# A change to a kernel

A Trainium2 kernel in Tile for eight cores. Each change is traced through the code before it is run; then its result is given, and at the end why.

## The inputs

From the reference program:

~~~python
kernel_name = 'mk_vit_tower_d1_tok_img1024_r4_9b05f6'
~~~

The reference program's inputs, by name, type and shape, before any split over the cores:

~~~text
x: bfloat16 [32, 3, 96, 96]
L0_tok_W: bfloat16 [256, 768]
L0_tok_b: bfloat16 [256]
L0_tok_cls_token: bfloat16 [1, 1, 256]
L0_tok_pos_embedding: bfloat16 [1, 37, 256]
L0_attn_Wq: bfloat16 [256, 256]
L0_attn_bq: bfloat16 [256]
L0_attn_Wk: bfloat16 [256, 256]
L0_attn_bk: bfloat16 [256]
L0_attn_Wv: bfloat16 [256, 256]
L0_attn_bv: bfloat16 [256]
L0_attn_Wo: bfloat16 [256, 256]
L0_attn_bo: bfloat16 [256]
L0_attn_gamma: bfloat16 [256]
L0_attn_beta: bfloat16 [256]
L0_ffn_switch_w: bfloat16 [256, 8]
L0_ffn_switch_b: bfloat16 [8]
L0_ffn_w1: bfloat16 [8, 256, 1024]
L0_ffn_b1: bfloat16 [8, 1024]
L0_ffn_w2: bfloat16 [8, 1024, 256]
L0_ffn_b2: bfloat16 [8, 256]
~~~

## The kernel

This version passes the check below.

~~~python
import contextlib
import numpy as np
from concourse import mybir
import concourse.bass as bass
from concourse.libnrt import PhysicalAddress, get_dma_mask_from_physical, logical_to_physical_core_id
BF = mybir.dt.bfloat16
F16 = mybir.dt.float16
F32 = mybir.dt.float32
AL = mybir.AluOpType
AF = mybir.ActivationFunctionType
AX = mybir.AxisListType
NEG = -1e30
CAP = 64
LIM = 64
def input_shard_spec():
    return {"x": (("core_a", "core_b", "hbm"), None, None, None)}
def _consts():
    import ml_dtypes
    cols = {}
    parts = []
    off = 0
    def add(name, a):
        nonlocal off
        full = np.zeros((128, a.shape[1]), np.float32)
        full[: a.shape[0]] = a
        cols[name] = (off, 128, a.shape[1])
        parts.append(full)
        off += a.shape[1]
    p = np.arange(128)
    sel = np.zeros((128, 128))
    for c in range(128):
        t = c % 64
        if t < 37:
            sel[t, c] = 1
            sel[37, c] = 1 if t > 0 else 0
            sel[38, c] = 1 if t == 0 else 0
        else:
            sel[39, c] = 1
    add("sel", sel)
    t = np.arange(37)
    mask = np.zeros((40, 37))
    mask[:37] = np.where(t[None, :] > t[:, None], NEG, 0.0)
    mask[39] = 1.0
    add("mask", mask)
    pads = [q for q in range(128) if q % 64 >= 37]
    negI = np.where((p[:, None] % 64) == t[None, :], -1.0, 0.0)
    blk = ((p[:, None] // 64) == (p[None, :] // 64)) * ((p[:, None] % 64) < 37) * 1.0
    for q, k in zip(pads, range(1, 37)):
        negI[q] = np.where(k > t, NEG, 0.0)
        blk[q] = (p % 64) == k
    add("negI", negI)
    add("blk", blk)
    add("hmask", ((p[:, None] // 16) == np.arange(8)[None, :]) * 1.0)
    add("iota8", np.where((p[:, None] % 64) < 37, np.arange(8)[None, :], -1.0))
    add("tri", (p[:, None] < p[None, :]) * 1.0)
    add("off8", np.tile(np.arange(8)[None, :] * 256.0, (128, 1)))
    add("offr", np.stack([np.arange(8) * 256.0, np.ones(8)]))
    return np.concatenate(parts, 1).astype(ml_dtypes.bfloat16), cols
def kernel(tc, ins, outs):
    nc = tc.nc
    out = outs[0]
    x = ins["x"]
    carr, cidx = _consts()
    cdram = nc.inline_tensor(carr, name="kconsts")
    NS = 8 * CAP
    with contextlib.ExitStack() as st:
        sb = st.enter_context(tc.sbuf_pool(name="sb", bufs=1))
        ps = st.enter_context(tc.psum_pool(name="ps", bufs=7))
        fps = st.enter_context(tc.psum_pool(name="fps", bufs=1))
        def pst(shape, dt=F32):
            n = int(np.prod(shape[1:]))
            t = ps.tile([128, 2048 // (4 if dt == F32 else 2)], dt, name="bank", tag="bank")
            v = t[:, 0:n]
            if len(shape) == 3:
                v = v.rearrange("p (a b) -> p a b", b=shape[2])
            elif len(shape) == 4:
                v = v.rearrange("p (a b c) -> p a b c", b=shape[2], c=shape[3])
            return v
        xa = sb.tile([72, 1536], BF, name="xa")
        nc.sync.dma_start(out=xa[:], in_=x.rearrange("b c (hp ph) w -> (b c hp) (ph w)", ph=16))
        wT = sb.tile([128, 6, 256], BF, name="wT")
        nc.scalar.dma_start_transpose(out=wT[:], in_=ins["L0_tok_W"][:, :])
        nc.scalar.preload_act_table_set("natural_log_exp_and_others")
        cst = sb.tile([128, carr.shape[1]], BF, name="cst")
        nc.sync.dma_start(out=cst[:], in_=cdram[:, :])
        def C(name):
            o, r, w = cidx[name]
            return cst[0:r, o: o + w]
        identt = sb.tile([128, 128], BF, name="identt")
        nc.gpsimd.memset(identt[:], 1.0)
        nc.gpsimd.affine_select(out=identt[:], in_=identt[:], compare_op=AL.is_equal, fill=0.0,
                                base=0, pattern=[[-1, 128]], channel_multiplier=1)
        ident = identt[:]
        pos = sb.tile([128, 256], BF, name="pos")
        nc.vector.memset(pos[:].bitcast(mybir.dt.uint32), 0)
        zt = sb.tile([128, 512], BF, name="zt")
        nc.vector.memset(zt[:].bitcast(mybir.dt.uint32), 0)
        rows = sb.tile([128, 5, 256], BF, name="rows")
        nc.vector.memset(rows[:].rearrange("p a b -> p (a b)").bitcast(mybir.dt.uint32), 0)
        swb = sb.tile([128, 8], BF, name="swb")
        nc.vector.memset(swb[:], 0.0)
        nc.sync.dma_start(out=pos[0:37, :], in_=ins["L0_tok_pos_embedding"][0])
        nc.sync.dma_start(out=pos[37:38, :], in_=ins["L0_tok_b"][:].unsqueeze(0))
        nc.sync.dma_start(out=pos[38:39, :], in_=ins["L0_tok_cls_token"][0])
        wk = sb.tile([128, 2, 256], BF, name="wk")
        wq = sb.tile([128, 2, 256], BF, name="wq")
        wv = sb.tile([128, 2, 256], BF, name="wv")
        wo = sb.tile([128, 2, 256], BF, name="wo")
        for t, n in ((wk, "Wk"), (wq, "Wq"), (wv, "Wv"), (wo, "Wo")):
            nc.sync.dma_start(out=t[:], in_=ins["L0_attn_" + n].rearrange("(a p) k -> p a k", p=128))
        bnat = sb.tile([4, 128], BF, name="bnat")
        b1n = sb.tile([64, 128], BF, name="b1n")
        nc.gpsimd.dma_start(out=bnat[0:2, :], in_=ins["L0_attn_bq"].rearrange("(a p) -> a p", p=128))
        nc.gpsimd.dma_start(out=bnat[2:4, :], in_=ins["L0_attn_bk"].rearrange("(a p) -> a p", p=128))
        swt = sb.tile([128, 2, 8], BF, name="swt")
        nc.scalar.dma_start(out=swt[:], in_=ins["L0_ffn_switch_w"].rearrange("(a p) k -> p a k", p=128))
        for i, (n, eng) in enumerate((("bv", nc.gpsimd), ("gamma", nc.sync), ("beta", nc.sync), ("bo", nc.sync))):
            eng.dma_start(out=rows[0:1, i, :], in_=ins["L0_attn_" + n][:].unsqueeze(0))
        nc.sync.dma_start(out=b1n[:], in_=ins["L0_ffn_b1"].rearrange("e (a p) -> (e a) p", p=128))
        b2 = sb.tile([128, 4, 256], BF, name="b2")
        last_small = nc.gpsimd.dma_start(out=swb[0:1, :], in_=ins["L0_ffn_switch_b"][:].unsqueeze(0))
        w1a = sb.tile([128, 8, 2, 1024], BF, name="w1a")
        w2a = sb.tile([128, 8, 8, 256], BF, name="w2a")
        w1 = []
        w2 = []
        nw = 0
        for t, n in ((w1a, "w1"), (w2a, "w2")):
            for e in range(8):
                d = nc.sync.dma_start(out=t[:, e], in_=ins["L0_ffn_" + n][e].rearrange("(a p) f -> p a f", p=128))
                nw += 1
                if nw == 8:
                    for j in range(2):
                        nc.sync.dma_start(out=b2[64 * j: 64 * j + 64], in_=ins["L0_ffn_b2"].rearrange("(k j) d -> j k d", j=2)[j].partition_broadcast(64))
                if nw == 1:
                    tc.add_manual_dep(d.ins, last_small.ins.name, mybir.DependencyInfo(
                        mybir.DependencyClass.Sync, mybir.DependencyReason.DATA), reason="bulk weights after the small loads")
        for e in range(8):
            w1.append(w1a[:, e])
            w2.append(w2a[:, e])
        epst = sb.tile([128, 1], F32, name="epst")
        nc.vector.memset(epst[:], 1e-5)
        ones = sb.tile([128, 128], BF, name="ones")
        nc.vector.memset(ones[:], 1.0)
        bosh = sb.tile([128, 8], BF, name="bosh")
        bosr = sb.tile([128, 8], BF, name="bosr")
        nc.gpsimd.memset(bosr[:], 0.0)
        xT = sb.tile([128, 6, 4, 64], BF, name="xT")
        nc.vector.memset(xT[:].rearrange("p a b c -> p (a b c)").bitcast(mybir.dt.uint32), 0)
        va = sb.tile([128, 2, 16, 17], BF, name="va")
        nc.gpsimd.memset(va[:], 1.0)
        pT = [[sb.tile([128, 296 + 32], BF, name=f"pT{g}{c}") for c in range(2)] for g in range(2)]
        for g in range(2):
            for c in range(2):
                nc.gpsimd.memset(pT[g][c][:, 296:], 1.0)
        qT = sb.tile([128, 2, 4, 64], BF, name="qT")
        nc.gpsimd.memset(qT[:], 0.0)
        iot = sb.tile([128, NS], F16, name="iot")
        ioti = sb.tile([128, NS], mybir.dt.int32, name="ioti")
        nc.gpsimd.iota(ioti[:], pattern=[[256, 8], [1, CAP]], base=1, channel_multiplier=0)
        nc.gpsimd.tensor_copy(iot[:], ioti[:])
        every = sb.tile([128, 7, 512], BF, name="every")
        hmx = sb.tile([128, 8, 74], BF, name="hmx")
        nc.gpsimd.tensor_copy(hmx[:], C("hmask").unsqueeze(2).to_broadcast((128, 8, 74)))
        nIx = sb.tile([128, 37, 8], BF, name="nIx")
        nc.gpsimd.tensor_copy(nIx[:], C("negI").unsqueeze(2).to_broadcast((128, 37, 8)))
        fbank = fps.tile([128, 512], F32, name="fbank")
        def fill(n, w=512):
            for _ in range(n):
                nc.tensor.matmul(fbank[:, 0:w], zt[:, 0:128], zt[:, 0:w], start=True, stop=True)
        def gate(n, w=256):
            for _ in range(2 * n):
                nc.tensor.matmul(fbank[:, 0:w], zt[:, 0:128], h2[:, 0, 0:w], start=True, stop=True)
        st.enter_context(tc.manual_schedule(engines={
            mybir.EngineType.PE, mybir.EngineType.DVE, mybir.EngineType.Activation}))
        fill(6)
        xav = xa[:].rearrange("p (h ph wp pw) -> p h ph wp pw", h=2, ph=8, wp=6)
        xap = sb.tile([72, 2, 6, 8, 16], BF, name="xap")
        for h in range(2):
            nc.vector.tensor_copy(xap[:, h], xav[:, h].rearrange("p ph wp pw -> p wp ph pw"))
        xps = []
        for h in range(2):
            p = pst([128, 3, 4, 36])
            pv = p.rearrange("p c b (hp wp) -> p b c hp wp", wp=6)
            for wp in range(6):
                nc.tensor.matmul(pv[:, :, :, :, wp], xap[:, h, wp].rearrange("p a b -> p (a b)"), ident[0:72, 0:72], start=True, stop=True)
            xps.append(p)
        fill(1)
        xTv = xT[:].rearrange("p (c h) b t -> p h c b t", h=2)
        nc.scalar.copy(xTv[:, 0, :, :, 1:37], xps[0])
        nc.vector.tensor_copy(xTv[:, 1, :, :, 1:37], xps[1])
        LN = {}
        def rstd(mv, name):
            ln = sb.tile([128, 1], F32, name=name + "ln")
            nc.scalar.activation(ln[:], mv[:, 1:2], AF.Ln, bias=epst[:, 0:1])
            LN[name] = ln
            rs = sb.tile([128, 1], F32, name=name + "rs")
            nc.scalar.activation(rs[:], ln[:], AF.Exp, scale=-0.5)
            return rs
        def stats(src, name):
            s6 = sb.tile([128, 6], F32, name=name + "s6")
            nc.vector.bn_stats(s6[:], src)
            mv = sb.tile([128, 2], F32, name=name + "mv")
            nc.vector.bn_aggr(mv[:], s6[:])
            return mv, rstd(mv, name)
        hb = sb.tile([128, 2, 256], F32, name="hb")
        hs = [sb.tile([128, 256], F32, name=f"hs{g}") for g in range(2)]
        xnT = sb.tile([128, 2, 256], BF, name="xnT")
        h2 = sb.tile([128, 2, 256], BF, name="h2")
        h2T = sb.tile([128, 2, 256], BF, name="h2T")
        xn2 = sb.tile([128, 2, 256], BF, name="xn2")
        onehot = sb.tile([128, 2, 8], BF, name="onehot")
        prob = sb.tile([128, 2], F32, name="prob")
        kb = sb.tile([128, 2, 8, 4, 64], BF, name="kb")
        nc.gpsimd.memset(kb[:].rearrange("p c h i t -> p (c h i) t")[:, :, 37:64], 0.0)
        kT = sb.tile([128, 2, 148], BF, name="kT")
        gb = sb.tile([128, 512], F32, name="gb")
        swbb = sb.tile([128, 8], F32, name="swbb")
        bcol = sb.tile([128, 4], F32, name="bcol")
        b1c = sb.tile([128, 64], F32, name="b1c")
        bq4 = sb.tile([128, 2], F32, name="bq4")
        wo2 = sb.tile([128, 2, 2, 256], BF, name="wo2")
        swc = sb.tile([128, 2, 2, 8], BF, name="swc")
        G = [dict(), dict()]
        def embed(g):
            G[g]["h"] = pst([128, 256])
            for k in range(6):
                nc.tensor.matmul(G[g]["h"], xT[:, k, 2 * g: 2 * g + 2, :].rearrange("p a b -> p (a b)"),
                                 wT[:, k, :], start=(k == 0), stop=False)
            nc.tensor.matmul(G[g]["h"], C("sel"), pos[:], start=False, stop=True)
        def apply1(g):
            mv, rs = G[g]["st"]
            xn = sb.tile([128, 256], BF, name=f"xn{g}")
            nc.vector.tensor_scalar(xn[:], G[g]["h"], mv[:, 0:1], rs[:, 0:1], AL.subtract, AL.mult)
            G[g]["xn"] = xn
        def xt(src, dst, eng=None):
            q = pst([128, 2, 128], BF)
            for c in range(2):
                nc.tensor.transpose(q[:, c, :], src[:, c * 128: c * 128 + 128], ident)
            if eng is None:
                nc.scalar.copy(dst, q)
            else:
                eng.tensor_copy(dst, q)
        def cmp(k, g):
            return xnT[:, k, g * 128: g * 128 + 128].rearrange("p (i t) -> p i t", t=64)[:, :, 0:37]
        def proj(g):
            for n, w in (("K", wk), ("Q", wq)):
                p = pst([128, 2, 74])
                for c in range(2):
                    for k in range(2):
                        nc.tensor.matmul(p[:, c, :], w[:, k, c * 128: c * 128 + 128], cmp(k, g), start=(k == 0), stop=(k == 1))
                G[g][n] = p
        def kev(g):
            for c in range(2):
                nc.scalar.activation(kT[:, c, g * 74: g * 74 + 74], G[g]["K"][:, c, :], AF.Identity, bias=bcol[:, 2 + c: 3 + c])
        def qev(g, c):
            nc.vector.tensor_scalar(qT[:, c, 2 * g: 2 * g + 2, 0:37], G[g]["Q"][:, c, :].rearrange("p (i t) -> p i t", t=37),
                                    0.25, bq4[:, c: c + 1], AL.mult, AL.add)
        def kbld(g, c):
            kk = kT[:, c, g * 74: g * 74 + 74].rearrange("p (i t) -> p i t", t=37)
            hm = hmx[:].rearrange("p h (i t) -> p h i t", t=37)
            n = 6 - 2 * g
            nc.vector.tensor_tensor(kb[:, c, 0:n, 2 * g: 2 * g + 2, 0:37], kk.unsqueeze(1).to_broadcast((128, n, 2, 37)), hm[:, 0:n], AL.mult)
            return nc.gpsimd.tensor_tensor(kb[:, c, n:8, 2 * g: 2 * g + 2, 0:37], kk.unsqueeze(1).to_broadcast((128, 8 - n, 2, 37)), hm[:, n:8], AL.mult)
        def vproj(g):
            p = pst([128, 256])
            for k in range(2):
                nc.tensor.matmul(p, xnT[:, k, g * 128: g * 128 + 128], wv[:, k, :], start=(k == 0), stop=False)
            nc.tensor.matmul(p, ones[:], rows[:, 0, :], start=False, stop=True)
            nc.scalar.copy(va[:, g, :, 0:16], p.rearrange("p (h d) -> p h d", d=16))
        def scores(g, c):
            S = pst([128, 8, 37])
            nc.tensor.matmul(S, C("sel"), C("mask").unsqueeze(1).to_broadcast((128, 8, 37)), start=True, stop=False)
            for j in range(2):
                nc.tensor.matmul(S[64 * j: 64 * j + 64], qT[:, c, 2 * g + j, :], kb[:, c, :, 2 * g + j, 0:37], start=False, stop=True)
            G[g]["S", c] = S
        def scoresT(g, c):
            T = pst([128, 8, 37])
            for h in range(8):
                for j in range(2):
                    nc.tensor.matmul(T[64 * j: 64 * j + 64, h, :], kb[:, c, h, 2 * g + j, :], qT[:, c, 2 * g + j, 0:37], start=(h == 0), stop=False)
            G[g]["T", c] = T
        def smax(g, c):
            m = sb.tile([128, 8], BF, name=f"m{g}{c}")
            nc.vector.tensor_reduce(m[:], G[g]["S", c], AX.X, AL.max)
            D = sb.tile([128, 37, 8], BF, name=f"D{g}{c}")
            nc.vector.tensor_tensor(D[:], m[:].unsqueeze(1).to_broadcast((128, 37, 8)), nIx[:], AL.mult)
            G[g]["D", c] = D
        def sexp(g, c):
            T = G[g]["T", c]
            nc.tensor.matmul(T, C("blk"), G[g]["D", c][:].rearrange("p t h -> p h t"), start=False, stop=True)
            nc.scalar.activation(pT[g][c][:, 0:296], T.rearrange("p a b -> p (a b)"), AF.Exp)
        def pv(g, c):
            if c == 0:
                G[g]["O"] = pst([128, 16, 17])
            O = G[g]["O"]
            for h in range(8):
                hh = c * 8 + h
                for j in range(2):
                    nc.tensor.matmul(O[64 * j: 64 * j + 64, hh, :], pT[g][c][64 * j: 64 * j + 37, h * 37: h * 37 + 64],
                                     va[64 * j: 64 * j + 37, g, hh, :], start=True, stop=True)
        def onorm(g):
            O = G[g]["O"]
            ri = sb.tile([128, 16], F32, name=f"ri{g}")
            nc.vector.reciprocal(ri[:], O[:, :, 16])
            on = sb.tile([128, 16, 16], BF, name=f"on{g}")
            nc.vector.tensor_tensor(on[:], O[:, :, 0:16], ri[:].unsqueeze(2).to_broadcast((128, 16, 16)), AL.mult)
            G[g]["on"] = on
        def oprojT(g):
            q = pst([128, 2, 128], BF)
            for c in range(2):
                nc.tensor.transpose(q[:, c, :], G[g]["on"][:].rearrange("p a b -> p (a b)")[:, c * 128: c * 128 + 128], ident)
            return q
        def oprojC(g, q):
            oT = sb.tile([128, 2, 128], BF, name=f"oT{g}")
            nc.scalar.copy(oT[:], q)
            G[g]["oT"] = oT
        def oproj(g, eng=None):
            oT = sb.tile([128, 2, 128], BF, name=f"oT{g}")
            xt(G[g]["on"][:].rearrange("p a b -> p (a b)"), oT[:], eng)
            G[g]["oT"] = oT
        def wproj(g, i):
            y = pst([128, 256])
            nc.tensor.matmul(y, ones[:], rows[:, 3 + i, :], start=True, stop=False)
            for c in range(2):
                nc.tensor.matmul(y, G[g]["oT"][:, c, :], wo2[:, c, i, :], start=False, stop=(c == 1))
            G[g]["y", i] = y
        def uproj(g):
            u = pst([128, 8])
            nc.tensor.matmul(u, ones[:], bosr[:], start=True, stop=False)
            for c in range(2):
                for i in range(2):
                    nc.tensor.matmul(u, G[g]["oT"][:, c, :], wshl[:, i, c, :], start=False, stop=(c + i == 2))
            G[g]["u"] = u
        yrs = sb.tile([128, 2], F32, name="yrs")
        yln = sb.tile([128, 2], F32, name="yln")
        ysq = sb.tile([128, 2], F32, name="ysq")
        mvt = sb.tile([128, 2, 2], F32, name="mvt")
        mvb = sb.tile([128, 2, 2], F32, name="mvb")
        vbe = sb.tile([128, 2], F32, name="vbe")
        nmb = sb.tile([128, 2], F32, name="nmb")
        hbc = sb.tile([128, 2, 256], F32, name="hbc")
        cov = sb.tile([128, 2], F32, name="cov")
        qq = sb.tile([128, 2], F32, name="qq")
        ln3 = sb.tile([128, 2], F32, name="ln3")
        rs3 = sb.tile([128, 2], F32, name="rs3")
        mean2 = sb.tile([128, 2], F32, name="mean2")
        nb3 = sb.tile([128, 2], F32, name="nb3")
        ub = sb.tile([128, 2, 8], F32, name="ub")
        uv = sb.tile([128, 2, 8], F32, name="uv")
        def one(t, g):
            return t[:, g: g + 1]
        def hbstat(g):
            s6 = sb.tile([128, 6], F32, name=f"hbs6{g}")
            nc.vector.bn_stats(s6[:], hb[:, g, :])
            G[g]["hs6"] = s6
        def hbder():
            for g in range(2):
                nc.vector.bn_aggr(mvb[:, g, :], G[g]["hs6"][:])
            nc.vector.tensor_scalar(nmb[:], mvb[:, :, 0], -2.0 / 256, None, AL.mult)
            nc.vector.tensor_scalar(vbe[:], mvb[:, :, 1], 1e-5, None, AL.add)
        def hbcen(g):
            nc.scalar.activation(hbc[:, g, :], hb[:, g, :], AF.Identity, bias=nmb[:, g: g + 1], scale=2.0 / 256)
        def ysum(g):
            yj = sb.tile([128, 256], F32, name=f"yj{g}")
            nc.scalar.activation(yj[:], G[g]["y", 0], AF.Square, accum_out=one(ysq, g))
        def ylog(g):
            nc.scalar.activation(one(yln, g), one(ysq, g), AF.Ln, bias=epst[:, 0:1], scale=1.0 / 256)
        def yexp(g):
            nc.scalar.activation(one(yrs, g), one(yln, g), AF.Exp, scale=-0.5)
        def tstat(g):
            s6 = sb.tile([128, 6], F32, name=f"ts6{g}")
            nc.vector.bn_stats(s6[:], G[g]["y", 1])
            G[g]["s6"] = s6
        def tcov(g):
            tj = sb.tile([128, 256], F32, name=f"tj{g}")
            nc.vector.scalar_tensor_tensor(tj[:], G[g]["y", 1], 1.0, hbc[:, g, :], AL.mult, AL.mult, accum_out=one(cov, g))
        def taggr(g):
            nc.vector.bn_aggr(mvt[:, g, :], G[g]["s6"][:])
        def varq(g):
            (nc.vector if g else nc.gpsimd).tensor_scalar(one(qq, g), mvt[:, g, 1:2], one(yrs, g), one(cov, g), AL.mult, AL.add)
        def log3(g):
            nc.scalar.activation(one(ln3, g), one(qq, g), AF.Ln, bias=one(vbe, g), scale=one(yrs, g))
        def exp3(g):
            nc.scalar.activation(one(rs3, g), one(ln3, g), AF.Exp, scale=-0.5)
        def meanh(g):
            nc.gpsimd.tensor_scalar(one(mean2, g), mvt[:, g, 0:1], one(yrs, g), mvb[:, g, 0:1], AL.mult, AL.add)
        def uvec(g):
            nc.vector.scalar_tensor_tensor(uv[:, g, :], G[g]["u"], one(yrs, g), ub[:, g, :], AL.mult, AL.add)
        def resid(g):
            nc.vector.scalar_tensor_tensor(h2[:, g, :], G[g]["y", 1], one(yrs, g), hb[:, g, :], AL.mult, AL.add)
        def nbias(g):
            nc.gpsimd.tensor_scalar(one(nb3, g), one(mean2, g), -1.0, one(rs3, g), AL.mult, AL.mult)
        def apply3(g):
            nc.scalar.activation(xn2[:, g, :], h2[:, g, :], AF.Identity, bias=one(nb3, g), scale=one(rs3, g))
        def routeL(g):
            L = sb.tile([128, 8], F32, name=f"L{g}")
            nc.vector.scalar_tensor_tensor(L[:], uv[:, g, :], one(rs3, g), swbb[:], AL.mult, AL.add)
            G[g]["L"] = L
        def routeM(g):
            m8 = sb.tile([128, 8], F32, name=f"m8{g}")
            nc.vector.max(m8[:], G[g]["L"][:])
            G[g]["m8"] = m8
        def routeI(g):
            mi = sb.tile([128, 8], mybir.dt.uint32, name=f"mi{g}")
            nc.vector.max_index(mi[:], G[g]["m8"][:], G[g]["L"][:])
            G[g]["mi"] = mi
        def routeO(g):
            nc.vector.tensor_tensor(onehot[:, g, :], C("iota8"), G[g]["mi"][:, 0:1].to_broadcast((128, 8)), AL.is_equal)
        def rprob(g):
            nm = sb.tile([128, 1], F32, name=f"nm{g}")
            nc.gpsimd.tensor_scalar(nm[:], G[g]["m8"][:, 0:1], -1.0, None, AL.mult)
            ex = sb.tile([128, 8], F32, name=f"ex{g}")
            G[g]["ex"] = ex
            se = sb.tile([128, 1], F32, name=f"se{g}")
            nc.scalar.activation(ex[:], G[g]["L"][:], AF.Exp, bias=nm[:, 0:1], accum_out=se[:, 0:1])
            G[g]["se"] = se
        def rprob2(g):
            nc.vector.reciprocal(prob[:, g: g + 1], G[g]["se"][:])
            if g == 0:
                nc.gpsimd.tensor_scalar(h2p[:], h2[:, 0, :], G[0]["se"][:, 0:1], None, AL.mult)
        slot = sb.tile([128, 2], F32, name="slot")
        tmp = sb.tile([128, 2, 8], F32, name="tmp")
        Sel = sb.tile([128, 2, NS], BF, name="Sel")
        xsT = sb.tile([128, 2, NS], BF, name="xsT")
        h2p = sb.tile([128, 256], BF, name="h2p")
        H = NS // 2
        def rankmm(g):
            R = pst([128, 8])
            G[g]["R"] = R
            nc.tensor.matmul(R, ones[:], C("offr"), start=True, stop=False)
            nc.tensor.matmul(R, C("tri"), onehot[:, g, :], start=False, stop=(g == 0))
            if g:
                nc.tensor.matmul(R, ones[:], onehot[:, 0, :], start=False, stop=True)
        def rank2(g):
            nc.vector.scalar_tensor_tensor(tmp[:, g, :], G[g]["R"], 1.0, onehot[:, g, :], AL.mult, AL.mult, accum_out=slot[:, g: g + 1])
        CH = ((0, 128), (128, NS))
        def mksel(g, h):
            a, b = CH[h]
            nc.vector.tensor_scalar(Sel[:, g, a: b], iot[:, a: b], slot[:, g: g + 1], None, AL.is_equal)
        XS = {}
        def xsmm(g, h):
            a, b = CH[h]
            if g == 0 and h == 0:
                XS[0] = pst([128, 2, b - a])
            for k in range(2):
                if g == 0 and h:
                    XS[k + 1] = pst([128, b - a])
                nc.tensor.matmul(XS[k + 1] if h else XS[0][:, k, :], xn2[:, g, k * 128: k * 128 + 128], Sel[:, g, a: b],
                                 start=(g == 0 and h + (k == 0) > 0), stop=(g == 1 and h + k > 0))
        def xsev(h):
            a, b = CH[h]
            if h == 0:
                nc.vector.tensor_copy(xsT[:, :, a: b], XS[0])
            else:
                nc.scalar.copy(xsT[:, 0, a: b], XS[1])
                nc.vector.tensor_copy(xsT[:, 1, a: b], XS[2])
        SelT = sb.tile([128, 4, 2, 128], BF, name="SelT")
        gp = st.enter_context(tc.sbuf_pool(name="gp", bufs=3))
        Y = []
        SelTp = {}
        def selTp(ks, g):
            if not SelTp:
                SelTp[0] = pst([128, 4, 256], BF)
            for k in ks:
                nc.tensor.transpose(SelTp[0][:, k, g * 128: g * 128 + 128], Sel[:, g, k * 128: k * 128 + 128], ident)
        def selTev():
            nc.scalar.copy(SelT[:].rearrange("p a b c -> p a (b c)"), SelTp[0])
        def yh2():
            nc.tensor.matmul(Y[0], ident, h2p[:], start=True, stop=False)
        A = {}
        ring = []
        turn = [0]
        def rbank():
            i = turn[0] % 4
            turn[0] += 1
            if len(ring) < 4:
                ring.append(pst([128, 512]))
            return ring[i]
        def layer1(e):
            p = rbank().rearrange("p (f s) -> p f s", s=CAP)
            for f in range(8):
                for k in range(2):
                    nc.tensor.matmul(p[:, f, :], w1[e][:, k, f * 128: f * 128 + 128], xsT[:, k, e * CAP: e * CAP + CAP],
                                     start=(k == 0), stop=(k == 1))
            z = gp.tile([128, 8, CAP], F32, name="z", tag="z")
            nc.vector.tensor_tensor(z[:], p, b1c[:, 8 * e: 8 * e + 8].unsqueeze(2).to_broadcast((128, 8, CAP)), AL.add)
            a = gp.tile([128, 8, CAP], BF, name="a", tag="a", bufs=8)
            nc.scalar.activation(a[:], z[:], AF.Gelu_apprx_tanh)
            A[e] = a
        def layer2(k):
            p = rbank()[:, 0:256]
            for f in range(8):
                for j in range(2):
                    nc.tensor.matmul(p[64 * j: 64 * j + 64], A[2 * k + j][:, f, :], w2[2 * k + j][:, f, :], start=(f == 0), stop=(f == 7))
            yk = gp.tile([128, 256], BF, name="yk", tag="yk", bufs=4)
            nc.vector.tensor_tensor(yk[:], p, b2[:, k, :], AL.add)
            return yk
        def layer2h(k):
            yk = gp.tile([128, 256], BF, name="yk", tag="yk", bufs=4)
            for h in range(2):
                p = rbank()[:, 0:128]
                for f in range(8):
                    for j in range(2):
                        nc.tensor.matmul(p[64 * j: 64 * j + 64], A[2 * k + j][:, f, :], w2[2 * k + j][:, f, h * 128: h * 128 + 128], start=(f == 0), stop=(f == 7))
                nc.vector.tensor_tensor(yk[:, h * 128: h * 128 + 128], p, b2[:, k, h * 128: h * 128 + 128], AL.add)
            return yk
        def combine(k, yk):
            for g in range(2):
                nc.tensor.matmul(Y[g], SelT[:, k, g, :], yk[:], start=(g == 1 and k == 0), stop=False)
        def combineh(k, yk, h):
            for g in range(2):
                nc.tensor.matmul(Y[g][:, h * 128: h * 128 + 128], SelT[:, k, g, :], yk[:, h * 128: h * 128 + 128], start=False, stop=(h == 1))
        wmean = sb.tile([128, 3], F32, name="wmean")
        swf = sb.tile([128, 2, 8], F32, name="swf")
        sg = sb.tile([128, 2, 2, 8], F32, name="sg")
        sgb = sb.tile([128, 3, 2, 8], BF, name="sgb")
        gcols = sb.tile([128, 6], F32, name="gcols")
        sgc = sb.tile([128, 2, 8], F32, name="sgc")
        pbo = sb.tile([128, 2, 8], BF, name="pbo")
        sghl = sb.tile([128, 2, 2, 8], BF, name="sghl")
        wshl = sb.tile([128, 2, 2, 8], BF, name="wshl")
        bsw = sb.tile([128, 8], F32, name="bsw")
        woT = sb.tile([128, 2, 2, 128], BF, name="woT")
        std1 = sb.tile([128, 2], F32, name="std1")
        def gcol(i):
            return gcols[:, 2 * i: 2 * i + 2].unsqueeze(2).to_broadcast((128, 2, 8))
        embed(0)
        embed(1)
        G[0]["st"] = stats(G[0]["h"], "l10")
        G[1]["st"] = stats(G[1]["h"], "l11")
        p = pst([128, 4], BF)
        nc.tensor.transpose(p, bnat[:, :], ident[0:4, 0:4])
        pg = pst([128, 512])
        nc.tensor.matmul(pg, ones[:], rows[:, 1:3, :].rearrange("p a b -> p (a b)"), start=True, stop=True)
        p2 = pst([128, 3, 8])
        nc.tensor.matmul(p2[:, 0, :], ones[:], swb[:], start=True, stop=True)
        for c in range(2):
            nc.tensor.matmul(p2[:, 1, :], ones[:], swt[:, c, :], start=(c == 0), stop=(c == 1))
        for i in range(3):
            for c in range(2):
                nc.tensor.matmul(p2[:, 2, 2 * i + c: 2 * i + c + 1], rows[:, 1 + i, c * 128: c * 128 + 128], identt[:, 0:1], start=True, stop=True)
        pw = pst([128, 2, 2, 128], BF)
        for d in range(2):
            for c in range(2):
                nc.tensor.transpose(pw[:, d, c, :], wo[:, c, d * 128: d * 128 + 128], ident)
        apply1(0)
        nc.scalar.copy(hs[0][:], G[0]["h"])
        xt(G[0]["xn"], xnT[:, :, 0:128])
        nc.vector.tensor_copy(bcol[:], p)
        apply1(1)
        nc.scalar.copy(hs[1][:], G[1]["h"])
        nc.vector.tensor_scalar(bq4[:], bcol[:, 0:2], 0.25, None, AL.mult)
        nc.vector.tensor_copy(swbb[:], p2[:, 0, :])
        nc.vector.scalar_tensor_tensor(swf[:], p2[:, 1:2, :].to_broadcast((128, 2, 8)), -1.0 / 256, swt[:], AL.mult, AL.add)
        nc.gpsimd.tensor_copy(swc[:, :, 0, :], swf[:])
        nc.gpsimd.tensor_tensor(swc[:, :, 1, :], swf[:], swc[:, :, 0, :], AL.subtract)
        nc.vector.tensor_copy(gcols[:], p2[:, 2, 0:6])
        nc.vector.tensor_copy(woT[:], pw)
        fill(1)
        proj(0)
        kev(0)
        xt(G[1]["xn"], xnT[:, :, 128:256])
        nc.scalar.copy(gb[:], pg)
        qev(0, 0)
        kbld(0, 0)
        qev(0, 1)
        kbld(0, 1)
        nc.vector.tensor_tensor(sg[:, 0], swf[:], gcol(0), AL.mult)
        nc.vector.tensor_tensor(sg[:, 1], swf[:], gcol(1), AL.mult)
        nc.vector.tensor_copy(sgb[:, 0:2], sg[:])
        nc.vector.tensor_tensor(sgb[:, 2], sg[:, 1], sgb[:, 1], AL.subtract)
        proj(1)
        kev(1)
        vproj(0)
        px = pst([128, 2, 8])
        for c in range(2):
            for i in range(2):
                nc.tensor.matmul(px[:, 0, :], xnT[:, c, 0: 128], swc[:, c, i, :], start=(c + i == 0), stop=(c + i == 2))
        for c in range(2):
            for i in range(2):
                nc.tensor.matmul(px[:, 1, :], xnT[:, c, 128: 256], swc[:, c, i, :], start=(c + i == 0), stop=(c + i == 2))
        pb = pst([128, 64], BF)
        nc.tensor.transpose(pb, b1n[:], ident[0:64, 0:64])
        nc.scalar.copy(b1c[:], pb)
        xsw = sb.tile([128, 2, 8], F32, name="xsw")
        nc.scalar.copy(xsw[:], px)
        for g in range(2):
            nc.scalar.activation(std1[:, g: g + 1], LN[f"l1{g}"][:], AF.Exp, scale=0.5)
        scores(0, 0)
        scoresT(0, 0)
        smax(0, 0)
        pm = pst([128, 3, 8])
        for c in range(2):
            for d in range(2):
                nc.tensor.matmul(pm[:, 2, c: c + 1], woT[:, d, c, :], ones[:, 0:1], start=(d == 0), stop=(d == 1))
        for i in range(3):
            for c in range(2):
                nc.tensor.matmul(pm[:, min(i, 1), :], ones[:], sgb[:, i, c, :], start=(c == 0 and i < 2), stop=(c == 1 and i != 1))
        nc.vector.scalar_tensor_tensor(sgc[:], pm[:, 0:1, :].to_broadcast((128, 2, 8)), -1.0 / 256, sg[:, 0], AL.mult, AL.add)
        nc.vector.tensor_copy(bsw[:], pm[:, 1, :])
        nc.vector.tensor_scalar(wmean[:, 0:2], pm[:, 2, 0:2], -1.0 / 256, None, AL.mult)
        nc.gpsimd.tensor_copy(sghl[:, 0], sgc[:])
        nc.gpsimd.tensor_tensor(sghl[:, 1], sgc[:], sghl[:, 0], AL.subtract)
        qev(1, 0)
        scores(0, 1)
        kbld(1, 0)
        scoresT(0, 1)
        for c in range(2):
            nc.scalar.activation(wo2[:, c, 0, :], wo[:, c, :], AF.Identity, bias=wmean[:, c: c + 1])
        smax(0, 1)
        qev(1, 1)
        last_kb = kbld(1, 1)
        nc.gpsimd.tensor_tensor(pbo[:], sgc[:], gcol(2), AL.mult)
        for c in range(2):
            nc.gpsimd.tensor_tensor(wo2[:, c, 1, :], wo2[:, c, 0, :], gb[:, 0:256], AL.mult)
        for g in range(2):
            last_hb = nc.gpsimd.tensor_tensor(hb[:, g, :], hs[g][:], gb[:, 256:512], AL.add)
            if g == 0:
                tc.add_manual_dep(last_hb.ins, last_kb.ins.name, mybir.DependencyInfo(
                    mybir.DependencyClass.NoSync, mybir.DependencyReason.DATA), reason="keys first")
        fill(1, 256)
        sexp(0, 0)
        vproj(1)
        bj = sb.tile([1, 256], F32, name="bj")
        nc.scalar.activation(bj[:], rows[0:1, 3, :], AF.Identity, scale=-1.0 / 256, accum_out=wmean[0:1, 2:3])
        nc.scalar.activation(rows[0:1, 3, :], rows[0:1, 3, :], AF.Identity, bias=wmean[0:1, 2:3])
        last_row = nc.gpsimd.tensor_tensor(rows[0:1, 4, :], rows[0:1, 3, :], gb[0:1, 0:256], AL.mult)
        ms = nc.gpsimd.memset(every[:].rearrange("p a b -> p (a b)").bitcast(mybir.dt.uint32), 0)
        for z in (last_hb, last_row):
            tc.add_manual_dep(ms.ins, z.ins.name, mybir.DependencyInfo(
                mybir.DependencyClass.NoSync, mybir.DependencyReason.DATA), reason="clear the landing area when Pool is idle")
        scores(1, 0)
        fill(1, 256)
        sexp(0, 1)
        smax(1, 0)
        scoresT(1, 0)
        pv(0, 0)
        scores(1, 1)
        sexp(1, 0)
        pv(0, 1)
        hbstat(0)
        hbstat(1)
        hbder()
        smax(1, 1)
        scoresT(1, 1)
        fill(1)
        hbcen(0)
        sexp(1, 1)
        onorm(0)
        pv(1, 0)
        hbcen(1)
        fill(1, 192)
        oproj(0)
        pv(1, 1)
        fill(1)
        wproj(0, 0)
        ysum(0)
        pc = pst([128, 5, 8])
        for c in range(2):
            for d in range(2):
                for i in range(2):
                    nc.tensor.matmul(pc[:, c, :], woT[:, d, c, :], sghl[:, i, d, :], start=(d + i == 0), stop=(d + i == 2))
        for c in range(2):
            nc.tensor.matmul(pc[:, 4, :], ones[:], pbo[:, c, :], start=(c == 0), stop=(c == 1))
        onorm(1)
        nc.vector.tensor_copy(wshl[:, 0], pc[:, 0:2, :])
        nc.vector.tensor_copy(bosr[0:1, :], pc[0:1, 4, :])
        nc.vector.tensor_copy(bosh[:], pc[:, 4, :])
        nc.vector.tensor_tensor(wshl[:, 1], pc[:, 0:2, :], wshl[:, 0], AL.subtract)
        nc.vector.tensor_tensor(bosr[32:33, :], pc[32:33, 4, :], bosh[32:33, :], AL.subtract)
        for g in range(2):
            nc.gpsimd.tensor_scalar(ub[:, g, :], xsw[:, g, :], std1[:, g: g + 1], None, AL.mult)
            nc.gpsimd.tensor_tensor(ub[:, g, :], ub[:, g, :], bsw[:], AL.add)
        q1 = oprojT(1)
        wproj(0, 1)
        oprojC(1, q1)
        ylog(0)
        yexp(0)
        uproj(0)
        tstat(0)
        tcov(0)
        taggr(0)
        varq(0)
        wproj(1, 0)
        wproj(1, 1)
        uproj(1)
        meanh(0)
        ysum(1)
        ylog(1)
        yexp(1)
        log3(0)
        exp3(0)
        uvec(0)
        tstat(1)
        tcov(1)
        taggr(1)
        uvec(1)
        varq(1)
        resid(0)
        fill(9)
        log3(1)
        meanh(1)
        exp3(1)
        routeL(0)
        nbias(0)
        resid(1)
        nbias(1)
        apply3(0)
        routeM(0)
        routeL(1)
        routeI(0)
        apply3(1)
        routeM(1)
        routeO(0)
        rankmm(0)
        routeI(1)
        routeO(1)
        rankmm(1)
        rank2(0)
        mksel(0, 0)
        fill(1, 256)
        rank2(1)
        xsmm(0, 0)
        selTp([0], 0)
        mksel(0, 1)
        mksel(1, 0)
        xsmm(1, 0)
        mksel(1, 1)
        xsmm(0, 1)
        selTp([1], 0)
        xsmm(1, 1)
        rprob(0)
        rprob(1)
        nc.scalar.preload_act_table_set("gelu_apprx_tanh_and_others")
        xsev(0)
        xsev(1)
        cnt = pst([128, 8])
        for g in range(2):
            nc.tensor.matmul(cnt, ones[:], onehot[:, g, :], start=(g == 0), stop=(g == 1))
        def overflow():
            n_most = nc.values_load(most[0:1, 0:1], min_val=0, max_val=148)
            with tc.If(n_most > LIM):
                over = sb.tile([128, 2, 8], F32, name="over")
                for g in range(2):
                    nc.vector.tensor_scalar(over[:, g, :], C("off8"), -1.0, slot[:, g: g + 1], AL.mult, AL.add)
                    nc.vector.scalar_tensor_tensor(over[:, g, :], over[:, g, :], float(LIM), onehot[:, g, :], AL.is_gt, AL.mult)
                fz = sb.tile([128, 2, 256], F32, name="fz")
                nc.vector.memset(fz[:], 0.0)
                fa = sb.tile([128, 8, 256], BF, name="fa")
                fx = sb.tile([128, 2, 256], BF, name="fx")
                fp = [pst([128, 256]) for _ in range(3)]
                for g in range(2):
                    for k in range(2):
                        nc.tensor.matmul(fp[k][:, 0:128], xn2[:, g, k * 128: k * 128 + 128], ident, start=True, stop=True)
                        nc.vector.tensor_copy(fx[:, k, g * 128: g * 128 + 128], fp[k][:, 0:128])
                with tc.For_i(0, 8, 1) as e:
                    for f in range(8):
                        p = fp[f % 2]
                        for k in range(2):
                            nc.tensor.matmul(p, w1a[:, bass.ds(e, 1), k, f * 128: f * 128 + 128].rearrange("p o f -> p (o f)"),
                                             fx[:, k, :], start=(k == 0), stop=(k == 1))
                        nc.scalar.activation(fa[:, f, :], p, AF.Gelu_apprx_tanh, bias=b1c[:, bass.ds(8 * e + f, 1)])
                    for g in range(2):
                        q = fp[2]
                        for f in range(8):
                            nc.tensor.matmul(q, fa[:, f, g * 128: g * 128 + 128],
                                             w2a[:, bass.ds(e, 1), f, :].rearrange("p o d -> p (o d)"), start=(f == 0), stop=(f == 7))
                        nc.vector.scalar_tensor_tensor(fz[:, g, :], q, over[:, g, bass.ds(e, 1)], fz[:, g, :], AL.mult, AL.add)
                fo = sb.tile([128, 2, 256], BF, name="fo")
                for g in range(2):
                    nc.vector.tensor_copy(fo[:, g, :], fz[:, g, :])
                    nc.tensor.matmul(Y[g], ident, fo[:, g, :], start=False, stop=False)
        layer1(0)
        most = sb.tile([128, 1], mybir.dt.int32, name="most")
        nc.vector.tensor_reduce(most[:], cnt, AX.X, AL.max)
        layer1(1)
        rprob2(0)
        rprob2(1)
        layer1(2)
        layer1(3)
        layer1(4)
        layer1(5)
        layer1(6)
        layer1(7)
        selTp([2, 3], 0)
        selTp([0, 1, 2, 3], 1)
        Y += [pst([128, 256]) for g in range(2)]
        yh2()
        y0 = layer2(0)
        selTev()
        y1 = layer2(1)
        y2 = layer2(2)
        y3 = layer2h(3)
        combine(0, y0)
        combine(1, y1)
        combine(2, y2)
        overflow()
        combineh(3, y3, 0)
        combineh(3, y3, 1)
        ob = sb.tile([128, 2, 256], BF, name="ob")
        nc.scalar.activation(ob[:, 0, :], Y[0], AF.Identity, scale=prob[:, 0:1])
        nc.vector.scalar_tensor_tensor(ob[:, 1, :], Y[1], prob[:, 1:2], h2[:, 1, :], AL.mult, AL.add)
        ov = out.rearrange("(r g j) t d -> t j (r g) d", g=2, j=2)
        obf = ob[:].rearrange("p g d -> p (g d)")
        for j in range(2):
            (nc.sync if j == 0 else nc.scalar).dma_start(out=ov[:, j, 0:2], in_=ob[64 * j: 64 * j + 37])
        with tc.collective(replica_groups=[list(range(8))], shared_outs=[every[:]], sems=2) as cc:
            near, far = cc.sems
            for arm in tc.SwitchCoreId([mybir.EngineType.Pool]):
                node = arm.node_id_4
                rank = arm.logical % 8
                root = arm.logical - rank
                phys = [logical_to_physical_core_id(root + r, node, trn_type="TRN2") for r in range(8)]
                masks = [get_dma_mask_from_physical(phys[r], phys[0]) for r in range(8)]
                if rank == 0:
                    cc.wait_entry_barrier(synchronizes=[every[:]])
                    cc.wait_inc(near, 2 * sum(bin(m).count("1") for m in masks[1:4]), acquire=[every[:, 0:3]])
                    cc.wait_inc(far, 2 * sum(bin(m).count("1") for m in masks[4:8]), acquire=[every[:, 3:7]])
                else:
                    to = PhysicalAddress.from_phys(phys[0], node_id=node)
                    for j in range(2):
                        cc.remote_dma(every[64 * j: 64 * j + 37, rank - 1, :], obf[64 * j: 64 * j + 37], remote_sem=near if rank < 4 else far,
                                      pid=to.pnc, routing_id=to.rid, dma_engine_mask=masks[rank])
        for a, b in ((0, 3), (3, 7)):
            for j in range(2):
                (nc.sync if j == 0 else nc.scalar).dma_start(out=ov[:, j, 2 + 2 * a: 2 + 2 * b],
                                                             in_=every[64 * j: 64 * j + 37, a: b].rearrange("p r (g d) -> p (r g) d", g=2))
~~~

## The check

Each version is built for the chip and then run in the instruction-level simulator with its race detector on. The run must end, and the outputs must be finite and agree with the reference within bounds. A version can fail by a data race, a semaphore race, a deadlock, NaN or inf, wrong values, a read of memory that it has not written, or a refusal by the build. The simulator fills memory that was never written with NaN and refuses most reads of bytes that still belong to an earlier tile. Tile gives a tile its slot at its first write; tiles of one tag take their slots in the order in which the code first writes them, while other ready work may be reordered; a deadlock over slots is found when the kernel is built. The race detector takes semaphore waits and drains, with what follows from them, as order. Queue order serves between TensorE's matmuls and transposes, except in the row-tile case below; on another engine it does not order a compute instruction's write after an earlier compute instruction's read, whatever the distance. It also counts as data races, when nothing orders them, two engines on one PSUM bank and 32-partition quadrant, reads included; two matmuls from different row tiles of one tiling mode into one bank and quadrant; and two Pool instructions in which different Q7 cores both read or both write the same 16 partitions, the cores being counted from each operand's start partition. A wait on an engine's compute instruction covers its earlier compute instructions. Most reads of SBUF or PSUM bytes last written under another tensor's name are refused, padding included.

## Change 1, to the kernel above

~~~diff
--- before.py
+++ after.py
@@ -514,7 +514,6 @@
         swf = sb.tile([128, 2, 8], F32, name="swf")
         sg = sb.tile([128, 2, 2, 8], F32, name="sg")
         sgb = sb.tile([128, 3, 2, 8], BF, name="sgb")
-        gcols = sb.tile([128, 6], F32, name="gcols")
         sgc = sb.tile([128, 2, 8], F32, name="sgc")
         pbo = sb.tile([128, 2, 8], BF, name="pbo")
         sghl = sb.tile([128, 2, 2, 8], BF, name="sghl")
@@ -523,26 +522,18 @@
         woT = sb.tile([128, 2, 2, 128], BF, name="woT")
         std1 = sb.tile([128, 2], F32, name="std1")
         def gcol(i):
-            return gcols[:, 2 * i: 2 * i + 2].unsqueeze(2).to_broadcast((128, 2, 8))
+            return xsw[:, 2, 2 * i: 2 * i + 2].unsqueeze(2).to_broadcast((128, 2, 8))
         embed(0)
         embed(1)
         G[0]["st"] = stats(G[0]["h"], "l10")
         G[1]["st"] = stats(G[1]["h"], "l11")
         p = pst([128, 4], BF)
         nc.tensor.transpose(p, bnat[:, :], ident[0:4, 0:4])
-        pg = pst([128, 512])
-        nc.tensor.matmul(pg, ones[:], rows[:, 1:3, :].rearrange("p a b -> p (a b)"), start=True, stop=True)
-        p2 = pst([128, 3, 8])
+        p2 = pst([128, 2, 8])
         nc.tensor.matmul(p2[:, 0, :], ones[:], swb[:], start=True, stop=True)
         for c in range(2):
             nc.tensor.matmul(p2[:, 1, :], ones[:], swt[:, c, :], start=(c == 0), stop=(c == 1))
-        for i in range(3):
-            for c in range(2):
-                nc.tensor.matmul(p2[:, 2, 2 * i + c: 2 * i + c + 1], rows[:, 1 + i, c * 128: c * 128 + 128], identt[:, 0:1], start=True, stop=True)
-        pw = pst([128, 2, 2, 128], BF)
-        for d in range(2):
-            for c in range(2):
-                nc.tensor.transpose(pw[:, d, c, :], wo[:, c, d * 128: d * 128 + 128], ident)
+        fill(3)
         apply1(0)
         nc.scalar.copy(hs[0][:], G[0]["h"])
         xt(G[0]["xn"], xnT[:, :, 0:128])
@@ -554,65 +545,48 @@
         nc.vector.scalar_tensor_tensor(swf[:], p2[:, 1:2, :].to_broadcast((128, 2, 8)), -1.0 / 256, swt[:], AL.mult, AL.add)
         nc.gpsimd.tensor_copy(swc[:, :, 0, :], swf[:])
         nc.gpsimd.tensor_tensor(swc[:, :, 1, :], swf[:], swc[:, :, 0, :], AL.subtract)
-        nc.vector.tensor_copy(gcols[:], p2[:, 2, 0:6])
-        nc.vector.tensor_copy(woT[:], pw)
         fill(1)
         proj(0)
         kev(0)
         xt(G[1]["xn"], xnT[:, :, 128:256])
-        nc.scalar.copy(gb[:], pg)
         qev(0, 0)
         kbld(0, 0)
         qev(0, 1)
         kbld(0, 1)
-        nc.vector.tensor_tensor(sg[:, 0], swf[:], gcol(0), AL.mult)
-        nc.vector.tensor_tensor(sg[:, 1], swf[:], gcol(1), AL.mult)
-        nc.vector.tensor_copy(sgb[:, 0:2], sg[:])
-        nc.vector.tensor_tensor(sgb[:, 2], sg[:, 1], sgb[:, 1], AL.subtract)
+        vproj(0)
         proj(1)
         kev(1)
-        vproj(0)
-        px = pst([128, 2, 8])
-        for c in range(2):
-            for i in range(2):
-                nc.tensor.matmul(px[:, 0, :], xnT[:, c, 0: 128], swc[:, c, i, :], start=(c + i == 0), stop=(c + i == 2))
-        for c in range(2):
-            for i in range(2):
-                nc.tensor.matmul(px[:, 1, :], xnT[:, c, 128: 256], swc[:, c, i, :], start=(c + i == 0), stop=(c + i == 2))
-        pb = pst([128, 64], BF)
-        nc.tensor.transpose(pb, b1n[:], ident[0:64, 0:64])
-        nc.scalar.copy(b1c[:], pb)
-        xsw = sb.tile([128, 2, 8], F32, name="xsw")
-        nc.scalar.copy(xsw[:], px)
+        pg = pst([128, 512])
+        nc.tensor.matmul(pg, ones[:], rows[:, 1:3, :].rearrange("p a b -> p (a b)"), start=True, stop=True)
+        scores(0, 0)
+        scoresT(0, 0)
+        nc.scalar.copy(gb[:], pg)
+        smax(0, 0)
+        qev(1, 0)
+        kbld(1, 0)
+        scores(0, 1)
+        scoresT(0, 1)
+        px = pst([128, 4, 16])
+        for g in range(2):
+            for c in range(2):
+                for i in range(2):
+                    nc.tensor.matmul(px[:, g, 0:8], xnT[:, c, g * 128: g * 128 + 128], swc[:, c, i, :], start=(c + i == 0), stop=(c + i == 2))
+        for i in range(3):
+            for c in range(2):
+                nc.tensor.matmul(px[:, 2, 2 * i + c: 2 * i + c + 1], rows[:, 1 + i, c * 128: c * 128 + 128], identt[:, 0:1], start=True, stop=True)
+        xsw = sb.tile([128, 3, 8], F32, name="xsw")
+        nc.scalar.copy(xsw[:], px[:, 0:3, 0:8])
         for g in range(2):
             nc.scalar.activation(std1[:, g: g + 1], LN[f"l1{g}"][:], AF.Exp, scale=0.5)
-        scores(0, 0)
-        scoresT(0, 0)
-        smax(0, 0)
-        pm = pst([128, 3, 8])
-        for c in range(2):
-            for d in range(2):
-                nc.tensor.matmul(pm[:, 2, c: c + 1], woT[:, d, c, :], ones[:, 0:1], start=(d == 0), stop=(d == 1))
-        for i in range(3):
-            for c in range(2):
-                nc.tensor.matmul(pm[:, min(i, 1), :], ones[:], sgb[:, i, c, :], start=(c == 0 and i < 2), stop=(c == 1 and i != 1))
-        nc.vector.scalar_tensor_tensor(sgc[:], pm[:, 0:1, :].to_broadcast((128, 2, 8)), -1.0 / 256, sg[:, 0], AL.mult, AL.add)
-        nc.vector.tensor_copy(bsw[:], pm[:, 1, :])
-        nc.vector.tensor_scalar(wmean[:, 0:2], pm[:, 2, 0:2], -1.0 / 256, None, AL.mult)
-        nc.gpsimd.tensor_copy(sghl[:, 0], sgc[:])
-        nc.gpsimd.tensor_tensor(sghl[:, 1], sgc[:], sghl[:, 0], AL.subtract)
-        qev(1, 0)
-        scores(0, 1)
-        kbld(1, 0)
-        scoresT(0, 1)
-        for c in range(2):
-            nc.scalar.activation(wo2[:, c, 0, :], wo[:, c, :], AF.Identity, bias=wmean[:, c: c + 1])
         smax(0, 1)
         qev(1, 1)
         last_kb = kbld(1, 1)
-        nc.gpsimd.tensor_tensor(pbo[:], sgc[:], gcol(2), AL.mult)
-        for c in range(2):
-            nc.gpsimd.tensor_tensor(wo2[:, c, 1, :], wo2[:, c, 0, :], gb[:, 0:256], AL.mult)
+        first = nc.gpsimd.tensor_tensor(sg[:, 0], swf[:], gcol(0), AL.mult)
+        tc.add_manual_dep(first.ins, last_kb.ins.name, mybir.DependencyInfo(
+            mybir.DependencyClass.NoSync, mybir.DependencyReason.DATA), reason="keys first")
+        nc.gpsimd.tensor_tensor(sg[:, 1], swf[:], gcol(1), AL.mult)
+        nc.gpsimd.tensor_copy(sgb[:, 0:2], sg[:])
+        nc.gpsimd.tensor_tensor(sgb[:, 2], sg[:, 1], sgb[:, 1], AL.subtract)
         for g in range(2):
             last_hb = nc.gpsimd.tensor_tensor(hb[:, g, :], hs[g][:], gb[:, 256:512], AL.add)
             if g == 0:
@@ -624,16 +598,41 @@
         bj = sb.tile([1, 256], F32, name="bj")
         nc.scalar.activation(bj[:], rows[0:1, 3, :], AF.Identity, scale=-1.0 / 256, accum_out=wmean[0:1, 2:3])
         nc.scalar.activation(rows[0:1, 3, :], rows[0:1, 3, :], AF.Identity, bias=wmean[0:1, 2:3])
+        pw = pst([128, 2, 2, 128], BF)
+        for d in range(2):
+            for c in range(2):
+                nc.tensor.transpose(pw[:, d, c, :], wo[:, c, d * 128: d * 128 + 128], ident)
+        nc.scalar.copy(woT[:], pw)
         last_row = nc.gpsimd.tensor_tensor(rows[0:1, 4, :], rows[0:1, 3, :], gb[0:1, 0:256], AL.mult)
-        ms = nc.gpsimd.memset(every[:].rearrange("p a b -> p (a b)").bitcast(mybir.dt.uint32), 0)
-        for z in (last_hb, last_row):
-            tc.add_manual_dep(ms.ins, z.ins.name, mybir.DependencyInfo(
-                mybir.DependencyClass.NoSync, mybir.DependencyReason.DATA), reason="clear the landing area when Pool is idle")
         scores(1, 0)
         fill(1, 256)
         sexp(0, 1)
         smax(1, 0)
         scoresT(1, 0)
+        pb = pst([128, 64], BF)
+        nc.tensor.transpose(pb, b1n[:], ident[0:64, 0:64])
+        nc.scalar.copy(b1c[:], pb)
+        pm = pst([128, 3, 8])
+        for c in range(2):
+            for d in range(2):
+                nc.tensor.matmul(pm[:, 2, c: c + 1], woT[:, d, c, :], ones[:, 0:1], start=(d == 0), stop=(d == 1))
+        for i in range(3):
+            for c in range(2):
+                nc.tensor.matmul(pm[:, min(i, 1), :], ones[:], sgb[:, i, c, :], start=(c == 0 and i < 2), stop=(c == 1 and i != 1))
+        nc.vector.scalar_tensor_tensor(sgc[:], pm[:, 0:1, :].to_broadcast((128, 2, 8)), -1.0 / 256, sg[:, 0], AL.mult, AL.add)
+        nc.vector.tensor_copy(bsw[:], pm[:, 1, :])
+        nc.vector.tensor_scalar(wmean[:, 0:2], pm[:, 2, 0:2], -1.0 / 256, None, AL.mult)
+        nc.gpsimd.tensor_copy(sghl[:, 0], sgc[:])
+        nc.gpsimd.tensor_tensor(sghl[:, 1], sgc[:], sghl[:, 0], AL.subtract)
+        nc.gpsimd.tensor_tensor(pbo[:], sgc[:], gcol(2), AL.mult)
+        for c in range(2):
+            nc.scalar.activation(wo2[:, c, 0, :], wo[:, c, :], AF.Identity, bias=wmean[:, c: c + 1])
+        for c in range(2):
+            last_wo = nc.gpsimd.tensor_tensor(wo2[:, c, 1, :], wo2[:, c, 0, :], gb[:, 0:256], AL.mult)
+        ms = nc.gpsimd.memset(every[:].rearrange("p a b -> p (a b)").bitcast(mybir.dt.uint32), 0)
+        for z in (last_hb, last_row, last_wo):
+            tc.add_manual_dep(ms.ins, z.ins.name, mybir.DependencyInfo(
+                mybir.DependencyClass.NoSync, mybir.DependencyReason.DATA), reason="clear the landing area when Pool is idle")
         pv(0, 0)
         scores(1, 1)
         sexp(1, 0)
~~~

### Trace

1. Hunks in order.
 - The `gcols` tile is removed. `gcol(i)` now returns `xsw[:, 2, 2 * i: 2 * i + 2]`.
 - The early `pg` and `pw` banks go, `p2` shrinks to `[128, 2, 8]`, and `fill(3)` is added on `fbank`.
 - The copies to `gcols` and `woT` go. `gb` is copied later, `vproj(0)` moves ahead of `proj(1)`, and the `sg`/`sgb` operations move from VectorE to Pool.
 - `pg`, `scores(0, 0)`, `qev(1, 0)`, `kbld(1, 0)` and `scores(0, 1)` are reordered. `px` becomes `pst([128, 4, 16])` and carries the gamma, beta and bo columns. `xsw` grows to `[128, 3, 8]` and is filled by `nc.scalar.copy(xsw[:], px[:, 0:3, 0:8])`.
 - `pw`, `pb`, `pm`, `wo2` and the `every` memset move after `vproj(1)` or `scoresT(1, 0)`. The memset gains a dependency on `last_wo`.

2. `gcol` names `xsw`, which is assigned further down. Does any call come before the assignment? The calls are `first = nc.gpsimd.tensor_tensor(sg[:, 0], swf[:], gcol(0), AL.mult)`, then `gcol(1)` and `gcol(2)`, all below `xsw = sb.tile([128, 3, 8], F32, name="xsw")`. The closure therefore finds the name. The largest slice end is 2 * 2 + 2 = 6, so the Pool reads cover columns 0 to 5.

3. Do `p2`'s remaining readers fit its new shape? `swbb` reads `p2[:, 0, :]` and `swf` reads `p2[:, 1:2, :]`. Both rows are written by the matmuls left in place. The third row's only reader was the `gcols` copy, which is gone too.

4. Can the bank ring of seven deadlock? `manual_schedule` holds PE, VectorE and ScalarE to the written order, so the tiles with reads still to be issued are counted at each allocation.
 - At the first `xt`: h0, h1, `p`, `p2` and its own bank, five.
 - At `scoresT(0, 0)`: Q1, `pg`, S00 and T00, four, since `kev(1)` has already read K1.
 - At `px`: Q1 (read by the later `qev(1, 1)`), T00, S01, T01 and `px`, five.
 - At `pw`: T00 and Q1 are read, `vproj(1)` is evacuated, and T01 remains, so two.
 - At `pm`: T10 and `pm`, with `pb` already copied by `nc.scalar.copy(b1c[:], pb)`.

 No count reaches eight, so every needed release hangs on an instruction written earlier.

5. Could the Pool chain close a cycle? `pm` waits for `sgb`, which waits for `first`, which has a dependency on `last_kb`. That waits on `kT` from `kev(1)`, written before it. `last_wo` needs the `wo2` activation, which needs `wmean` from `pm`. The memset of `every` follows these. Nothing in the chain waits on a later item, so the edges run one way.

6. Are the moved Pool operands legal? `sg`, `swf`, `xsw`, `sgb`, `gb` and `wo2` are all SBUF. The Trainium skill's PSUM page forbids GpSimd any PSUM operand, and none appears. All of the `sg` operations start at partition 0, so each Q7 core keeps to its own 16 partitions.

7. Are rows and weights read before they are altered? The new `px` matmul with i = 2 reads `rows[:, 3, ...]`. The activation rewriting `rows[0:1, 3, :]` is written later, after `vproj(1)`, so the bo column is unmodified when read. `gb` is copied after `pg` and before `last_hb`, `last_row` and `last_wo`. `woT` is copied from `pw` before `pm` reads it.

8. Do the accumulation groups in `px` upset each other? For g = 0, `start` holds at c = i = 0, and `stop=(c + i == 2)` holds at c = i = 1. The group closes before g = 1 starts. The column matmuls are each `start=True, stop=True`. A later start clears only bits, not data, so the finished sums survive.

9. Which bytes of `px` does the copy read, and who wrote them? The row pitch is 16 fp32.
 - `px[:, 0, 0:8]`, flat columns 0 to 7, is written for g = 0.
 - `px[:, 1, 0:8]`, flat columns 16 to 23, is written for g = 1.
 - For row 2 the target is `px[:, 2, 2 * i + c: 2 * i + c + 1]`. At i = 0, c = 0 it is flat column 32. At i = 1, c = 0 it is 34. At the last trip, i = 2, c = 1, it is 37.

 The copy takes `px[:, 0:3, 0:8]`, so row 2 spans flat columns 32 to 39. Columns 38 and 39 are written by no matmul into this tile.

10. Does something else fill columns 38 and 39? The outputs are one column wide, and a `start` matmul clears bits over the bank without writing the unaddressed bytes; the PSUM page says they keep their old data. No memset touches `px`. `pst` only makes the tile and a view.
 The bank has probably had an earlier occupant: `xps`, h, K, Q, S and similar tiles have passed through the seven slots, many covering columns 38 and 39. Those bytes then still belong to the earlier tile. If the chosen slot never had them written, they are NaN bytes that the program never wrote. Either way the ScalarE copy reads bytes this tile has not written.

11. Does it matter that xsw columns 6 and 7 of row 2 have no reader? `ub` reads `xsw[:, g, :]` for g in 0 and 1, and `gcol` stops at column 5, so the stray values would not reach the output. The check refuses the read itself, however, and the copy executes unconditionally on every core. The removed form took care here with `p2[:, 2, 0:6]`.

12. Is anything met sooner? The earlier reordered work (`fill(3)`, `vproj(0)`, `pg`, `scores`) writes its tiles fully before their reads. `fbank` has no reader. `every` is still cleared, and `cc.wait_entry_barrier(synchronizes=[every[:]])` is untouched. No build fault or slot cycle was found in steps 2 to 6.

13. Weighing: the certain fault, independent of schedule, is `nc.scalar.copy(xsw[:], px[:, 0:3, 0:8])`, which reads two fp32 columns per partition that nothing wrote under `px`. The forecast is a refused read of unwritten or foreign bytes at that instruction, ahead of any numerical comparison.

Verdict before the run: it reads memory that it has not written, or goes out of bounds (chance of passing: 5 in 100).

### Result

The version read memory that it had not written, or went out of bounds.

~~~text
concourse.bass_interp.WorkerFailure: Worker process crashed during simulation: 1 (exit code 1), 2 (exit code 1), 3 (exit code 1), 4 (exit code 1), 5 (exit code 1), 6 (exit code 1), 7 (exit code 1), 8 (exit code 1)
Worker 1 raised RuntimeError: Attempt to read data for psum tensor bank_428 (id: 20) accessed memory that's potentially conflicting with
- bank_364 (line 72, id: 13)
(The other workers' errors are in this exception's `raised`, and on stderr.)
~~~

## Trying a fix

Steps 9 and 10 found this fault: `bank_428` (id 20) is likely `px`, whose copy reads unwritten columns 38 and 39. `bank_364` (id 13), seven ids earlier, likely left its bytes there. The repair must confine row 2 of the read to its six written columns.

~~~diff
--- before.py
+++ after.py
@@ -576,5 +576,6 @@
                 nc.tensor.matmul(px[:, 2, 2 * i + c: 2 * i + c + 1], rows[:, 1 + i, c * 128: c * 128 + 128], identt[:, 0:1], start=True, stop=True)
         xsw = sb.tile([128, 3, 8], F32, name="xsw")
-        nc.scalar.copy(xsw[:], px[:, 0:3, 0:8])
+        nc.scalar.copy(xsw[:, 0:2, :], px[:, 0:2, 0:8])
+        nc.scalar.copy(xsw[:, 2, 0:6], px[:, 2, 0:6])
         for g in range(2):
             nc.scalar.activation(std1[:, g: g + 1], LN[f"l1{g}"][:], AF.Exp, scale=0.5)
~~~

Both copies read only columns that a matmul wrote under `px`, and `ub` and `gcol` read only columns the copies fill. The patch adds one ScalarE instruction and no tile, so bank counts stand; `px` is released after the second copy, still ahead of later allocations. The risk is a second fault among the moved `pw`, `pm` and Pool operations, which the first run never reached. The slot and operand checks found none, so passing is likely. Chance of passing: 87 in 100.

The patched version passed the check.

The run confirms that both copies read only written columns and that no second fault stopped the check. The patched version was not run on a chip. The patch narrows the read and adds one ScalarE instruction; it gives up no part of the change. "which the first run never reached" is unproven for the `pw` transposes: they sit on TensorE and do not wait for the ScalarE copy. The try's "must" is stricter than the rule: writing columns 38 and 39 under `px` before the wide copy would meet it too (not run).

## Why change 1 failed

The check states the rule that decides the case: most reads of bytes last written under another tensor's name are refused. Before the change, `gcols` was filled from `p2[:, 2, 0:6]` alone, and `xsw` was copied from a tile whose two rows of eight were fully written.

A chip would likely be unharmed (not run): the PSUM page says bytes that a matmul does not write keep their old data, and nothing reads the copies of the two stale columns in `xsw`.

The trace in hindsight. The forecast was right, and steps 9 and 10 decided it. Step 4's first live-bank count is one too high by its own rule: every read of h0 (`stats`, `apply1(0)` and the copy to `hs[0]`) is written before the first `xt`, so h1, `p`, `p2` and the new bank make four, not five. Its other counts hold, and so does its conclusion.

Step 10 left two cases open, bytes of an earlier tile or bytes never written. The message settles it for worker 1: an earlier tile. Step 11's finding that columns 6 and 7 have no reader also holds, and shows why values were not the issue. The patched version leaves those two columns of `xsw` unwritten and passes.

To carry over. When a change pads a PSUM tile or merges several small results into one, compare the columns each matmul writes with those the single evacuating copy reads, row by row, even where the extra columns have no later reader.
